# A change to a kernel

A Trainium2 kernel in raw Bass. Each change is traced through the code before it is run; then its result is given, and at the end why.

## The inputs

From the reference program:

~~~python
kernel_name = 'mk_xattn_ffn_d4_seqx_r8_e48c22'
~~~

The reference program's inputs, by name, type and shape:

~~~text
x: float32 [128, 64, 128]
ctx_1024: float32 [128, 64, 128]
mask_Bx1xSxS2_ff0: float32 [128, 1, 64, 64]
mask_SxS2_bk1: bool [64, 64]
L0_xattn_w_q: float32 [128, 128]
L0_xattn_w_k: float32 [128, 128]
L0_xattn_w_v: float32 [128, 128]
L0_xattn_w_o: float32 [128, 128]
L0_ffn_W: float32 [128, 128]
L0_ffn_Wp: float32 [32, 128]
L0_ffn_bp: float32 [32]
L0_ffn_sim: float32 [32, 4]
L0_ffn_temp: float32 [1]
L0_ffn_Wd0: float32 [1, 128]
L0_ffn_Wu0: float32 [128, 1]
L0_ffn_Wd1: float32 [2, 128]
L0_ffn_Wu1: float32 [128, 2]
L0_ffn_Wd2: float32 [4, 128]
L0_ffn_Wu2: float32 [128, 4]
L0_ffn_Wd3: float32 [8, 128]
L0_ffn_Wu3: float32 [128, 8]
L1_xattn_Wq: float32 [128, 128]
L1_xattn_Wk: float32 [128, 128]
L1_xattn_Wv: float32 [128, 128]
L1_xattn_bv: float32 [128]
L1_xattn_Wo: float32 [128, 128]
L1_xattn_bo: float32 [128]
L1_ffn_gate_w: float32 [16, 128]
L1_ffn_w1: float32 [16, 128, 64]
L1_ffn_w3: float32 [16, 128, 64]
L1_ffn_w2: float32 [16, 64, 128]
L2_xattn_wo_w: float32 [128, 128]
L2_xattn_wo_b: float32 [128]
L2_ffn_W_r: float32 [128, 128]
L2_ffn_W_k: float32 [128, 128]
L2_ffn_W_v: float32 [128, 128]
L2_ffn_mu_r: float32 [128]
L2_ffn_mu_k: float32 [128]
L3_xattn_Wq: float32 [128, 128]
L3_xattn_bq: float32 [128]
L3_xattn_Wk: float32 [128, 128]
L3_xattn_bk: float32 [128]
L3_xattn_Wv: float32 [128, 128]
L3_xattn_bv: float32 [128]
L3_xattn_Wo: float32 [128, 128]
L3_xattn_bo: float32 [128]
L3_ffn_wqkv: float32 [2, 128, 1536]
L3_ffn_q_scale: float32 [2, 64]
L3_ffn_k_scale: float32 [2, 64]
L3_ffn_wo: float32 [2, 512, 128]
L3_ffn_ln_g: float32 [2, 128]
L3_ffn_ln_b: float32 [2, 128]
L3_ffn_w1: float32 [2, 128, 682]
L3_ffn_b1: float32 [2, 682]
L3_ffn_w2: float32 [2, 341, 128]
L3_ffn_b2: float32 [2, 128]
~~~

## The kernel

This version passes the check below. Parts that the changes do not touch are left out, as marked.

~~~python
from contextlib import ExitStack
import numpy as np
import concourse.bass as bass
from concourse import mybir
F32 = mybir.dt.float32
ACT = mybir.ActivationFunctionType
ALU = mybir.AluOpType
AX = mybir.AxisListType.X
P = 128
S = 64
NSEQ = 128
TILES = NSEQ * S // P
GT = 4
GROUPS = TILES // GT
GTOK = GT * P
GSEQ = GTOK // S
HEADS = 16
HD = P // HEADS
PAIRS = HEADS // 2
RG = 2
RH = HEADS // RG
RP = P // RG
VC = HD + 1
LN_EPS = 1e-5
LN_EXP = "natural_log_exp_and_others"
PROJ, RANKS = 32, (1, 2, 4, 8)
NLR, RSUM = len(RANKS), sum(RANKS)
# ... lines 28 to 31 left out
LHEADS, LD, LPAIRS = 8, 64, 4
INNER = LHEADS * LD
HALF = LD // 2
DEPTH = 2
# ... lines 36 to 42 stand in the diff
q_in_psum qk_in_psum qk_turned qt_ready r0_ready rec_ready relu_done r_in_psum root_steps rotated
route_in_psum router_copied scored shift_loaded shifted sig silu_done squared summed carried
# ... lines 45 to 47 left out
class Signal:
    def __init__(self, sem):
        self.sem, self.base, self.per, self.ahead = sem, 0, 0, 0
    def opens(self, per, ahead=0):
        self.per, self.ahead = per, ahead
# ... lines 53 to 55 left out
    def at(self, g, k):
        return g * self.per + (self.base + k)
def build_program(nc, w, x_in, ctx_t, mask_l2, mask_l3, out):
    with ExitStack() as ctx:
        def sb(name, shape, dt=F32):
            return ctx.enter_context(nc.sbuf_tensor(name, shape, dt))
        signals = {}
        def signal(name, per=0, ahead=0):
            if name not in signals:
                assert per == 0 or name in GROUP_SIGNALS, name
                signals[name] = Signal(ctx.enter_context(nc.semaphore(name)))
            signals[name].opens(per, ahead)
            return signals[name]
        def close_stage(groups=GROUPS):
# ... lines 70 to 77 left out
        attn_w = {n: sb("w_" + n, [P, P]) for n in (
            "L0_q", "L0_k", "L0_v", "L0_o", "L1_q", "L1_k", "L1_v", "L1_o", "L2_o",
            "L3_q", "L3_k", "L3_v", "L3_o")}
        row_bias = {n: sb("b_" + n, [P, P]) for n in ("L1_o", "L2_o", "L3_o")}
        col_bias = {n: sb("b_" + n, [P, 1]) for n in ("L1_v", "L3_v", "L3_q", "L3_k")}
# ... lines 83 to 87 left out
        kblk = [sb(f"kblk{i}", [P, RH, GTOK]) for i in range(2)]
        big_flat = sb("big_flat", [P, 5 * INNER])
        q_t = [sb(f"q_t{i}", [P, GTOK]) for i in range(2)]
        k_t = sb("k_t", [P, GTOK])
        v2 = [sb(f"v2{i}", [P, GSEQ, PAIRS, 2, VC]) for i in range(2)]
        x_norm = sb("x_norm", [P, GT, P])
        x_norm_t = sb("x_norm_t", [P, GTOK])
# ... lines 95 to 103 left out
        stats_all = sb("stats_all", [P, TILES, 6])
        mean_all, gap_all, dev_all, log_all, root_all, work_all, rstd_all = (
# ... lines 106 to 110 left out
        wide = [t[:, :, :].rearrange("p a b -> p (a b)")[:, i * GTOK:(i + 1) * GTOK]
# ... lines 112 to 132 left out
        rot_base = sb("rot_base", [P, 4, LD])
        rot = [sb(f"rot{l}", [P, 4, LD]) for l in range(DEPTH)]
# ... lines 135 to 141 left out
        masks = {n: sb("mask_16_" + n, [P, S], mybir.dt.bfloat16) for n in ("L1", "L3", "causal")}
# ... lines 143 to 150 left out
        floored = sb("floored", [P, 2 * LHEADS, 2])
# ... lines 152 to 154 left out
        ps_o = ctx.enter_context(nc.psum_tensor("ps_o", [P, 512], F32))
        ps_pj = ctx.enter_context(nc.psum_tensor("ps_pj", [P, 512], F32))
        carried = signal("carried", GT)
        loaded = signal("loaded")
        loaded_late = signal("loaded_late")
        zeroed = signal("zeroed")
        marked = signal("marked")
        drawn = signal("drawn")
        blanked = [signal("blanked0"), signal("blanked1")]
        picks_32 = probs[0][:, :, :].rearrange("p h k -> p (h k)")
# ... lines 165 to 171 stand in the diff
        late_loads += [(w_low[n][:, :], w["low_" + n]) for n in ("W", "Wp", "sim", "bp", "temp")]
        late_loads += [(w_route[:, 0:PROJ], w["low_WpT"]), (w_route[:, PROJ + NLR:ROUTE], w["low_Wd"]),
                       (w_up[0:RSUM, :], w["low_Wu"]), (w_gate[:, :], w["moe_gate"]), (w_1[:, :, :], w["moe_1"]),
                       (w_3[:, :, :], w["moe_3"]), (w_2[:, :, :], w["moe_2"])]
        late_loads += [(w_mix[n][:, :], w["mix_" + n]) for n in "rkv"]
        late_loads += [(mu[n][:, :], w["mu_" + n]) for n in "rk"]
        late_loads += [(rot_base[:, :, :], w["rot"]), (rot_scale[:, :, :, :], w["rot_scale"])]
# ... lines 179 to 183 left out
        def zero_keys_and_values(eng, i):
            blank = blanked[i]
            eng.memset(v2[i][:, :, :, :, :], 0.0).then_inc(blank.sem, 1)
            for j in range(2):
                eng.wait_ge(blank.sem, 1 + j)
# ... lines 189 to 205 stand in the diff
                    dve.memset(row_bias[n][:, :], 0.0).then_inc(zeroed.sem, 1)
                dve.memset(ones[:, :], 1.0).then_inc(zeroed.sem, 1)
                dve.memset(minus_half[:, :], -0.5).then_inc(marked.sem, 1)
                dve.memset(w_up[:, :], 0.0).then_inc(zeroed.sem, 1)
                dve.memset(gates[:, :, :], 0.0).then_inc(zeroed.sem, 1)
                zero_keys_and_values(dve, 0)
                for part_, s in zip(x_chunks, x_loaded):
                    dve.wait_ge(s.sem, 16)
                    for t in range(part_.start, part_.stop):
                        dve.bn_stats(stats_all[:, t, :], x[:, t, :]).then_inc(carried.sem, 1)
                dve.wait_ge(loaded.sem, 16 * len(loads))
                dve.tensor_scalar(masks["L3"][:, :], mask_l3_in[:, :], -NEG, NEG, ALU.mult, ALU.add)\
# ... lines 218 to 223 left out
            def _(pool):
# ... lines 225 to 230 left out
                pool.affine_select(out=ident[:, :], in_=ident[:, :], compare_op=ALU.not_equal, fill=1.0,
                                   base=0, pattern=[[-1, P]], channel_multiplier=1).then_inc(drawn.sem, 1)
                pool.wait_ge(drawn.sem, 2)
                pool.memset(mask_l1_sb[:, :], 0.0).then_inc(drawn.sem, 1)
                for b in range(2):
                    rows = mask_l1_sb[b * S:(b + 1) * S, :]
                    pool.wait_ge(drawn.sem, 3 + 2 * b)
                    pool.affine_select(out=rows, in_=rows, compare_op=ALU.is_gt, fill=NEG,
                                       base=0, pattern=[[-1, S]], channel_multiplier=1)\
# ... lines 240 to 244 left out
                for b in range(2):
                    rows = causal[b * S:(b + 1) * S, :]
                    pool.wait_ge(drawn.sem, 8 + b)
                    pool.affine_select(out=rows, in_=rows, compare_op=ALU.is_ge, fill=NEG,
                                       base=0, pattern=[[-1, S]], channel_multiplier=1)\
# ... lines 250 to 254 left out
                for k in range(3):
                    pool.affine_select(out=picks, in_=picks, compare_op=ALU.not_equal, fill=1.0, base=-EXPERTS * k,
                                       pattern=[[-2, EC], [-1, 2], [0, INTER]], channel_multiplier=1)\
# ... lines 258 to 264 stand in the diff
        bn_done = signal("bn_done")
        var_ready = signal("var_ready")
# ... lines 267 to 272 left out
        added = signal("added")
        chain_all = signal("chain_all")
# ... lines 275 to 316 left out
        def all_variances(dve):
            step = Steps(dve, chain_all, 0)
            dve.wait_ge(carried.sem, carried.base)
            step(dve.tensor_tensor(mean_all[:, :], stats_all[:, :, 1], stats_all[:, :, 4], ALU.add))
            step(dve.tensor_tensor(gap_all[:, :], stats_all[:, :, 1], stats_all[:, :, 4], ALU.subtract))
            step(dve.tensor_tensor(dev_all[:, :], stats_all[:, :, 2], stats_all[:, :, 5], ALU.add))
            step(dve.tensor_scalar(mean_all[:, :], mean_all[:, :], 0.5, None, ALU.mult))
            step(dve.tensor_tensor(gap_all[:, :], gap_all[:, :], gap_all[:, :], ALU.mult))
            step(dve.tensor_scalar(dev_all[:, :], dev_all[:, :], 1.0 / P, LN_EPS, ALU.mult, ALU.add))
            step(dve.scalar_tensor_tensor(out=dev_all[:, :], in0=gap_all[:, :], scalar=0.25, in1=dev_all[:, :],
                                          op0=ALU.mult, op1=ALU.add))
        def all_roots(act):
            act.wait_ge(chain_all.sem, chain_all.at(0, 7))
            act.activation(log_all[:, :], dev_all[:, :], ACT.Ln).then_inc(roots_all.sem, 1)
            act.wait_ge(roots_all.sem, roots_all.at(0, 1))
            act.activation(root_all[:, :], log_all[:, :], ACT.Exp, scale=-0.5).then_inc(roots_all.sem, 1)
        def all_newton(dve):
            step = Steps(dve, chain_all, 0, 7)
            dve.wait_ge(roots_all.sem, roots_all.at(0, 2))
            step(dve.tensor_tensor(work_all[:, :], root_all[:, :], root_all[:, :], ALU.mult))
            step(dve.tensor_tensor(work_all[:, :], work_all[:, :], dev_all[:, :], ALU.mult))
            step(dve.tensor_scalar(work_all[:, :], work_all[:, :], -0.5, 1.5, ALU.mult, ALU.add))
            step(dve.tensor_tensor(rstd_all[:, :], root_all[:, :], work_all[:, :], ALU.mult))
        def open_all():
            chain_all.opens(0, 11)
            roots_all.opens(0, 2)
# ... lines 343 to 402 left out
        def run_tiles(eng, body):
            for g in range(-1, 1):
                body(g)
            with eng.Fori(1, GROUPS - 1) as g:
                body(g)
            body(GROUPS - 1)
        def has(g):
            return not isinstance(g, int) or 0 <= g < GROUPS
        def wait_past(eng, s, g, k):
# ... lines 412 to 418 stand in the diff
            masked = mask_per_seq is not None
            open_front(GT, norm=False, carry=True)
            c_loaded = signal("c_loaded", 16)
            m_loaded = signal("m_loaded", 64 if masked else 0)
            k_placed = signal("k_placed", 16 * HEADS)
            k_in_psum = signal("k_in_psum", 1 if project else 0)
            kt_ready = signal("kt_ready", 1 if project else 0)
# ... lines 426 to 433 left out
            exp_ready = signal("exp_ready", GT)
# ... lines 435 to 442 left out
            bias_added = signal("bias_added", 1 if bv is not None else 0)
            bias_made = signal("bias_made_" + name)
            q_signal = qt_ready if project else xt_ready
# ... lines 446 to 451 stand in the diff
                @block.sync
                def _(sp):
                    def load(g, par):
                        wait_past(sp, v_in_psum, g - 1, 0)
                        sp.sem_inc(sp_turn.sem, 1)
                        wait_past(sp, c_loaded, g, 0)
                        sp.sem_inc(sp_turn.sem, 1)
                        src = ctx_t[:, bass.ds(g * GTOK, GTOK)].rearrange("p (b k) -> p b k", k=S)
                        sp.dma_start(ci[par][:, :, 0, :], src).then_inc(c_loaded.sem, 16)
                        if masked:
                            wait_past(sp, scored, g - 1, 0)
                            sp.sem_inc(sp_turn.sem, 1)
                            wait_past(sp, m_loaded, g, 0)
                            sp.sem_inc(sp_turn.sem, 1)
                            for c in range(RG):
                                for b in range(2):
                                    sp.dma_start(mask2[par][c * S:(c + 1) * S, :, b, :],
                                                 mask_per_seq[b * S:(b + 1) * S, bass.ds(g * GT, GT), :])\
                                      .then_inc(m_loaded.sem, 16)
                    def place_keys(g, par):
                        if project:
                            sp.wait_ge(kt_ready.sem, kt_ready.at(g, 1))
                            sp.sem_inc(sp_turn.sem, 1)
                        else:
                            sp.wait_ge(c_loaded.sem, c_loaded.at(g, 16))
                            sp.sem_inc(sp_turn.sem, 1)
                            wait_past(sp, k_placed, g, 0)
                            sp.sem_inc(sp_turn.sem, 1)
                        wait_past(sp, scored, g - 1, 0)
                        sp.sem_inc(sp_turn.sem, 1)
                        src = k_t[:, :] if project else ci[par][:, :, 0, :]
                        for h in range(HEADS):
                            rows = slice(h * HD, (h + 1) * HD)
                            dst = kblk[par][rows, h % RH, :]
# ... lines 486 to 501 stand in the diff
                        pool.wait_ge(x_norm_ready.sem, x_norm_ready.at(g, GT))
                        pool.sem_inc(pool_turn.sem, 1)
                        rows = x[:, bass.ds(g * GT, GT), :]
                        pool.tensor_tensor(rows, rows, out_bias[name][:, :].unsqueeze(1).broadcast_to([P, GT, P]),
                                           ALU.add).then_inc(bias_added.sem, 1)
                    pool.wait_ge(bias_made.sem, 3)
                    run_pipeline(pool, body, 0)
                @block.vector
                def _(dve):
                    def values_even(g, par):
                        dve.wait_ge(v_in_psum.sem, v_in_psum.at(g, 1))
                        wait_past(dve, summed, g - 1, 0)
                        src = ps_pj[0:S, :].rearrange("p (b r d) -> p b r d", b=GSEQ, d=HD)
                        dve.tensor_copy(v2[par][0:S, :, :, 0, 0:HD], src).then_inc(v_even.sem, 1)
# ... lines 516 to 592 left out
                    all_variances(dve)
                    all_newton(dve)
                    if bv is not None:
                        dve.tensor_copy(o[:, :, :].rearrange("p h d -> p (h d)"), bv[:, 0:1].broadcast_to([P, P]))\
                           .then_inc(bias_made.sem, 1)
                    run_pipeline(dve, body, 2)
                @block.scalar
# ... lines 600 to 606 stand in the diff
                        if bk is None:
                            act.activation(k_t[:, :], ps_pj[:, :], ACT.Copy).then_inc(kt_ready.sem, 1)
                        else:
                            act.activation(k_t[:, :], ps_pj[:, :], ACT.Identity, bias=bk[:, 0:1])\
                               .then_inc(kt_ready.sem, 1)
                    def values_odd(g, par):
                        act.wait_ge(v_in_psum.sem, v_in_psum.at(g, 1))
                        wait_past(act, summed, g - 1, 0)
                        src = ps_pj[S:P, :].rearrange("p (b r d) -> p b r d", b=GSEQ, d=HD)
                        act.activation(v2[par][S:P, :, :, 1, 0:HD], src, ACT.Copy).then_inc(v_odd.sem, 1)
                    def x_transposed(g, par):
                        act.wait_ge(xt_in_psum.sem, xt_in_psum.at(g, 1))
                        if project:
                            wait_past(act, q_in_psum, g, 0)
                            act.activation(x_norm_t[:, :], ps_pj[:, :], ACT.Copy).then_inc(xt_ready.sem, 1)
# ... lines 622 to 677 left out
                    all_roots(act)
                    if bv is not None:
                        act.wait_ge(bias_made.sem, 2)
                        act.activation(out_bias[name][:, :], projected, ACT.Copy).then_inc(bias_made.sem, 1)
                    run_pipeline(act, body, 2)
# ... lines 683 to 688 stand in the diff
                            pe.wait_ge(c_loaded.sem, c_loaded.at(g, 16))
                            pe.matmul(ps_pj[:, :], wk[:, :], ci[par][:, :, 0, :], start=True, stop=True)\
                              .then_inc(k_in_psum.sem, 1)
                    def turn_x(g):
                        if project:
                            pe.wait_ge(kt_ready.sem, kt_ready.at(g, 1))
# ... lines 695 to 709 left out
                    def scores(g, u, par):
# ... lines 711 to 717 left out
                        bank = ps_scores[u % 2]
                        plain = mask is None and not masked
                        for c in range(0 if plain else RG):
                            rows = slice(c * RP, (c + 1) * RP)
                            for b in range(2):
                                dst = bank[b * S:(b + 1) * S, c, :]
# ... lines 724 to 832 left out
        class Steps:
            def __init__(self, eng, sig, g, k=0):
                self.eng, self.sig, self.g, self.k = eng, sig, g, k
            def __call__(self, ins):
                self.k += 1
                ins.then_inc(self.sig.sem, 1)
                self.eng.wait_ge(self.sig.sem, self.sig.at(self.g, self.k))
# ... lines 840 to 844 left out
        def prepare_low_rank():
# ... lines 846 to 848 left out
            root_, work = small["c"][:, 0, 0:NLR], small["d"][:, 0, 0:NLR]
            temp = w_low["temp"]
            with nc.Block() as block:
                @block.vector
                def _(dve):
# ... lines 854 to 873 left out
                def _(act):
                    act.preload_act_table_set(LN_EXP)
                    act.wait_ge(prep.sem, prep.at(0, 2))
                    act.activation(temp[:, :], temp[:, :], ACT.Exp).then_inc(prep_act.sem, 1)
                    act.wait_ge(prep.sem, prep.at(0, 5))
                    act.activation(work, nrm, ACT.Ln).then_inc(prep_act.sem, 1)
                    act.wait_ge(prep_act.sem, 2)
                    act.activation(root_, work, ACT.Exp, scale=-0.5).then_inc(prep_act.sem, 1)
                @block.tensor
                def _(pe):
                    pe.wait_ge(prep.sem, prep.at(0, 4))
                    pe.matmul(ps_pj[:, 0:NLR], ones[0:PROJ, :], sq[0:PROJ, :], start=True, stop=True)\
                      .then_inc(prep_pe.sem, 1)
                    pe.wait_ge(prep.sem, prep.at(0, 12))
                    pe.matmul(ps_pj[:, 0:NLR], w_low["Wp"][:, :], sim[:, :], start=True, stop=True)\
                      .then_inc(prep_pe.sem, 1)
                    pe.matmul(ps_o[:, 0:PROJ], wide[0][0:PROJ, 0:P], ident[0:PROJ, 0:PROJ], start=True, stop=True)
                    pe.matmul(ps_o[:, PROJ:PROJ + NLR], wide[0][0:PROJ, 0:P], sim[:, :], start=True, stop=True)\
                      .then_inc(prep_pe.sem, 1)
        def low_rank_experts():
            open_front(1, norm=False, carry=True)
            route_in_psum = signal("route_in_psum", 1)
            chain = signal("chain", 25)
# ... lines 897 to 899 left out
            expo_ready = signal("expo_ready", 1)
            gates_ready = signal("gates_ready", NLR)
# ... lines 902 to 908 stand in the diff
                        if not first:
                            pe.wait_ge(xt_ready.sem, xt_ready.at(g - 1, 1))
                        transpose_x(pe, g)
                        pe.wait_ge(xt_ready.sem, xt_ready.at(g, 1))
                        if not first:
                            pe.wait_ge(chain.sem, chain.at(g - 1, 1))
# ... lines 915 to 919 left out
                    def base(g, par):
                        pe.wait_ge(added.sem, added.at(g, 0))
# ... lines 922 to 924 left out
                    def up(g):
# ... lines 926 to 931 left out
                        for u in range(GT):
                            last = pe.matmul(ps_o[:, u * P:(u + 1) * P], gates_t[:, u * P:(u + 1) * P],
                                             w_up[:, :], start=False, stop=True, skip_group_check=True)
                        last.then_inc(y_done.sem, 1)
                    def body(g, par, ahead, ahead2):
                        base(g, par)
# ... lines 938 to 943 stand in the diff
                @block.scalar
                def _(act):
                    act.preload_act_table_set(LN_EXP)
                    def route_exps(g):
                        act.wait_ge(norm_ready.sem, norm_ready.at(g, 1))
                        act.activation(tiny["b"][:, :], tiny["a"][:, :], ACT.Ln).then_inc(root_steps.sem, 1)
# ... lines 950 to 953 left out
                        act.activation(small["b"][:, :, 0:NLR], small["a"][:, :, 0:NLR], ACT.Exp)\
                           .then_inc(expo_ready.sem, 1)
                    def body(g, par, ahead, ahead2):
                        act.wait_ge(gates_in_psum.sem, gates_in_psum.at(g, 1))
                        act.wait_ge(y_done.sem, y_done.at(g, 0))
                        act.activation(gates_t[:, :], ps_pt[:, 1, :], ACT.Copy).then_inc(gates_t_ready.sem, 1)
                        if ahead:
                            route_exps(g + 1)
# ... lines 962 to 967 stand in the diff
                    run_groups_2(act, body)
                @block.vector
                def _(dve):
                    def col(t, i):
                        return small[t][:, :, i]
                    def choose(g, more):
                        step = Steps(dve, chain, g)
# ... lines 975 to 1037 left out
        def mixture():
            open_front(1, norm=False, carry=True)
            CH = 20
# ... lines 1041 to 1043 left out
            chain = signal("chain", CH)
# ... lines 1045 to 1047 left out
            expo_ready = signal("expo_ready", 1)
# ... lines 1049 to 1055 left out
            mixed = signal("mixed", EC, SLOTS)
            bank_g = [ps_scores[i][:, 0, :] for i in range(2)]
# ... lines 1058 to 1064 stand in the diff
                    def router(g, par):
                        pe.wait_ge(xt_ready.sem, xt_ready.at(g, 1))
                        for u in range(GT):
                            last = pe.matmul(ps_pj[:, u * EXPERTS:(u + 1) * EXPERTS],
# ... lines 1069 to 1118 left out
                def _(act):
# ... lines 1120 to 1150 left out
                def _(dve):
# ... lines 1152 to 1170 left out
                    def choose(g):
                        step = Steps(dve, chain, g, 3)
                        src, at = "e", 1
                        for dst in ("f", "g", "f", "g"):
# ... lines 1175 to 1177 left out
                            src, at = dst, 2 * at
# ... lines 1179 to 1212 left out
                    def body(g, par, ahead, ahead2):
# ... lines 1214 to 1228 left out
                        dve.tensor_tensor(flat, ps_o[:, :], flat, ALU.add).then_inc(added.sem, 1)
# ... lines 1230 to 1238 left out
                        combine(0, c)
                    run_groups_2(dve, body)
# ... lines 1241 to 1247 stand in the diff
            v_done = signal("v_done", 1)
            sig = signal("sig", 1)
            gated_v = signal("gated_v", 1)
# ... lines 1251 to 1253 left out
            bank_v = ps_o[:, :]
            k_act, gate = wide[0:2], wide[2:4]
            w_now = {"k": wide[4][:, 0:P], "r": wide[4][:, P:2 * P]}
# ... lines 1257 to 1263 stand in the diff
                        pe.wait_ge(xt_ready.sem, xt_ready.at(g, 1))
                        wait_past(pe, relu_done, g - 1, 0)
# ... lines 1266 to 1268 left out
                        pe.matmul(out_k, w_past["k"], past, start=False, stop=True).then_inc(k_in_psum.sem, 1)
                    def gates_in(g, par):
                        pe.wait_ge(xt_ready.sem, xt_ready.at(g, 1))
                        wait_past(pe, sig, g - 1, 0)
                        pe.sem_inc(pe_turn.sem, 1)
                        for b in range(GSEQ):
                            dst = bank_r[par][(b % 2) * S:(b % 2 + 1) * S, b // 2 * P:(b // 2 + 1) * P]
# ... lines 1276 to 1278 left out
                    def values(g, par):
                        pe.wait_ge(squared.sem, squared.at(g, 1))
                        wait_past(pe, gated_v, g, 0)
# ... lines 1282 to 1288 left out
                    def body(g, par):
                        if has(g):
                            values(g, par)
                        if has(g + 2):
                            turn(g + 2)
                        if has(g + 1):
# ... lines 1295 to 1305 stand in the diff
                        wait_past(act, r_in_psum, g - 1, 0)
                        act.activation(padded[par][:, :, 1:S + 1],
                                       ps_pj[:, :].rearrange("p (b t) -> p b t", t=S), ACT.Copy)\
                           .then_inc(xt_ready.sem, 1)
                    def clamp(g, par):
                        act.wait_ge(k_in_psum.sem, k_in_psum.at(g, 1))
                        wait_past(act, v_done, g - 1, 0)
                        act.activation(k_act[par], bank_k[par], ACT.Relu).then_inc(relu_done.sem, 1)
                    def gates_of(g, par):
                        act.wait_ge(r_in_psum.sem, r_in_psum.at(g, 1))
                        wait_past(act, added, g - 1, 0)
# ... lines 1317 to 1327 left out
                def _(pool):
                    def square(g, par):
                        pool.wait_ge(relu_done.sem, relu_done.at(g, 1))
                        pool.sem_inc(pool_turn.sem, 1)
                        pool.tensor_tensor(k_act[par], k_act[par], k_act[par], ALU.mult).then_inc(squared.sem, 1)
                    run_pipeline(pool, square, 0)
                @block.vector
                def _(dve):
# ... lines 1336 to 1362 left out
        def load_shifted(sp, g, par):
            half = P // 2
            rows = bass.ds(g * GT, GT)
            sp.dma_start(hi[par][:, :, 0:half], x[:, rows, 0:half]).then_inc(shift_loaded.sem, 16)
# ... lines 1367 to 1375 stand in the diff
                    load_shifted(sp, g + 1, 0)
            sp.wait_ge(first_rows.sem, 4)
            run_tiles(sp, body)
        def move_shifted(sp, last=False):
            def fetch(g, par):
                sp.dma_start(parked[par], out[:, bass.ds(g * GT, GT), :]).then_inc(fetched.sem, 16)
            def body(g, par):
                if not has(g + 2):
                    return
                if has(g):
                    sp.wait_ge(xt_in_psum.sem, xt_in_psum.at(g, 1))
                    sp.sem_inc(sp_turn.sem, 1)
                wait_past(sp, shift_loaded, g + 1, shift_loaded.per if has(g + 1) else 0)
                sp.sem_inc(sp_turn.sem, 1)
                load_shifted(sp, g + 2, par)
                if last:
                    if has(g):
                        sp.wait_ge(biased.sem, biased.at(g, biased.per))
                        sp.sem_inc(sp_turn.sem, 1)
                    wait_past(sp, fetched, g + 1, 16 if has(g + 1) else 0)
                    sp.sem_inc(sp_turn.sem, 1)
                    fetch(g + 2, par)
            sp.wait_ge(first_rows.sem, 4)
            run_pipeline(sp, body, 2)
        result_out = signal("result_out")
        biased = signal("biased")
# ... lines 1402 to 1484 stand in the diff
            shift_loaded.opens(3 * 16)
            qk_in_psum = signal("qk_in_psum", GT)
# ... lines 1487 to 1495 left out
            qk_copied = signal("qk_copied", GT)
# ... lines 1497 to 1500 left out
            exp_ready = signal("exp_ready", GT)
            sums_ready = signal("sums_ready", GT)
            rec_ready = signal("rec_ready", GT)
            p_scaled = signal("p_scaled", GT)
# ... lines 1505 to 1517 left out
            def wait_tile(eng, s, g, t, done=None):
                each = s.per // GT
                wait_past(eng, s, g, each * t + (each if done is None else done))
            def has_tile(g, t):
                return not isinstance(g, int) or 0 <= g * GT + t < TILES
# ... lines 1523 to 1529 stand in the diff
                        return q_t[0][:, t % GT * P:(t % GT + 1) * P]
                    def transpose_window(g):
# ... lines 1532 to 1782 left out
        def gated_mlp(l):
            NC = len(HC)
# ... lines 1785 to 1796 left out
            with nc.Block() as block:
                @block.sync
                def _(sp):
                    move_shifted(sp, last)
# ... lines 1801 to 1823 left out
                def _(act):
                    act.preload_act_table_set("gelu_and_others")
                    def copy_normed(g, par, wait_use):
                        act.wait_ge(xt_in_psum.sem, xt_in_psum.at(g, 1))
                        if wait_use:
                            act.wait_ge(a_in_psum.sem, a_in_psum.at(g - 1, 0))
                        act.activation(q_t[par][:, :], ps_pj[:, :], ACT.Identity, scale=ln_gb[l][:, 0:1],
                                       bias=ln_gb[l][:, 1:2]).then_inc(xt_ready.sem, 1)
                    def body(g, par, ahead):
                        for c, (at, m) in enumerate(HC):
                            act.wait_ge(g_in_psum.sem, g_in_psum.at(g, c + 1))
                            act.wait_ge(y_done.sem, y_done.at(g, 0))
                            act.activation(wide[3 + c][0:m, :], bank_g[c % 2][0:m, :], ACT.Gelu,
                                           bias=b_up1[l][0:m, NC + c:NC + c + 1]).then_inc(gelu_done.sem, 1)
                        if ahead:
                            copy_normed(g + 1, 1 - par, True)
                    copy_normed(0, 0, False)
                    run_groups(act, body)
# ... lines 1842 to 1872 left out
                def _(dve):
# ... lines 1874 to 1881 left out
                    def body(g, par):
# ... lines 1883 to 1896 left out
                        if now:
# ... lines 1898 to 1900 left out
                            dve.tensor_tensor(flat, ps_o[:, :], flat, ALU.add).then_inc(added.sem, 1)
# ... lines 1902 to 1906 left out
        v_rows = kblk[0][:, :, :].rearrange("p h t -> p (h t)")[:, 0:GT * INNER]
        flat_parts = kblk[1][:, :, :].rearrange("p h t -> p (h t)")
# ... lines 1909 to 1911 left out
        def wait_for_late_loads():
            with nc.Block() as block:
# ... lines 1914 to 1920 stand in the diff
        cross_attention("L1", 1.0 / np.sqrt(HD), mask=masks["L1"])
# ... lines 1922 to 1929 stand in the diff
            gated_mlp(l)
def rotary_tables():
    half = np.arange(0, LD, 2, dtype=np.float32)
    t = np.arange(S, dtype=np.float32)
    freqs = t[:, None] * (np.float32(1) / np.float32(10000) ** (half / np.float32(LD)))[None, :]
    freqs = np.concatenate([freqs, freqs], axis=1)
    base = (half + np.float32(0.4 * LD)) / np.float32(1.4 * LD)
    scale = base[None, :] ** ((t - S // 2) / np.float32(S // 2))[:, None]
    scale = np.concatenate([scale, scale], axis=1)
# ... lines 1939 to 1945 left out
        for c, (at, m) in enumerate(HC):
# ... lines 1947 to 1950 left out
    for c, (at, m) in enumerate(HC):
# ... lines 1952 to 2002 left out
~~~

## The check

Each version is built for the chip and then run in the instruction-level simulator with its race detector on. The run must end, and the outputs must be finite and agree with the reference within bounds. A version can fail by a data race, a semaphore race, a deadlock, NaN or inf, wrong values, a read of memory that it has not written, or a refusal by the build. The simulator fills memory that was never written with NaN and refuses most reads of bytes that still belong to an earlier tile. The race detector takes semaphore waits and drains, with what follows from them, as order. Queue order serves between TensorE's matmuls and transposes, except in the row-tile case below; on another engine it does not order a compute instruction's write after an earlier compute instruction's read, whatever the distance. It also counts as data races, when nothing orders them, two engines on one PSUM bank and 32-partition quadrant, reads included; two matmuls from different row tiles of one tiling mode into one bank and quadrant; and two Pool instructions in which different Q7 cores both read or both write the same 16 partitions, the cores being counted from each operand's start partition. A wait on an engine's compute instruction covers its earlier compute instructions. Most reads of SBUF or PSUM bytes last written under another tensor's name are refused, padding included.

## Change 1, to the kernel above

~~~diff
--- before.py
+++ after.py
@@ -36,7 +36,7 @@
 HID = 341
 HC = [(c * P, min(P, HID - c * P)) for c in range((HID + P - 1) // P)]
 GROUP_SIGNALS = """
-gated_v biased fetched qk_copied p_scaled bias_added a_in_psum added blended bn_done c_loaded chain damped exp_ready expo_ready g_in_psum gated
+gated_v mk_in_psum biased fetched qk_copied p_scaled bias_added a_in_psum added blended bn_done c_loaded chain damped exp_ready expo_ready g_in_psum gated
 gates_in_psum gates_ready gates_t_ready gelu_done hidden_in_psum k_in_psum k_placed
 kt_ready l_newton l_root l_squared ln_ready logit_ready lv_in_psum m_loaded max_ready
 mixed newton norm_ready norms o_ready ot_in_psum ot_ready picked products pt_ready pt_low
@@ -165,7 +165,7 @@
         x_chunks = [slice(i * TILES // 4, (i + 1) * TILES // 4) for i in range(4)]
         x_loaded = [signal(f"x_loaded{i}") for i in range(4)]
         loads = [(mask_l3_in[0:S, :], mask_l3), (mask_l3_in[S:P, :], mask_l3)]
-        loads += [(attn_w[n][:, :], w[n]) for n in attn_w if n.startswith("L0")]
+        loads += [(attn_w[n][:, :], w[n]) for n in attn_w if n.startswith("L0") and n != "L0_k"]
         late_loads = [(attn_w[n][:, :], w[n]) for n in attn_w if not n.startswith("L0")]
         late_loads += [(row_bias[n][0:1, :], w["b" + n]) for n in row_bias]
         late_loads += [(col_bias[n][:, :], w["b" + n]) for n in col_bias]
@@ -189,17 +189,73 @@
                 eng.memset(v2[i][j * S:(j + 1) * S, :, :, j, HD:VC], 1.0).then_inc(blank.sem, 1)
             eng.wait_ge(blank.sem, 3)
             eng.memset(kblk[i][:, :, :], 0.0).then_inc(blank.sem, 1)
+        class KeysAhead:
+            def __init__(self, name, groups=2, project=True):
+                self.name, self.groups, self.projects = name, groups, project
+                self.room = [wide[5], x_norm_t[:, :]][0:groups]
+                self.bank = [ps_pj[:, :], ps_o[:, :]][0:groups]
+                self.read = signal("ctx_ahead_" + name)
+                self.in_psum, self.copied = signal("k_in_psum"), signal("kt_ready")
+                self.placed = signal("k_placed")
+            def load(self, sp):
+                for i, room in enumerate(self.room):
+                    sp.dma_start(room, ctx_t[:, i * GTOK:(i + 1) * GTOK]).then_inc(self.read.sem, 16)
+            def project(self, pe):
+                if not self.projects:
+                    return
+                pe.wait_ge(self.read.sem, 16 * self.groups)
+                for room, bank in zip(self.room, self.bank):
+                    pe.matmul(bank, attn_w[self.name + "_k"][:, :], room, start=True, stop=True)\
+                      .then_inc(self.in_psum.sem, 1)
+            def copy(self, act):
+                if not self.projects:
+                    return
+                bias = col_bias.get(self.name + "_k")
+                for i, (room, bank) in enumerate(zip(self.room, self.bank)):
+                    act.wait_ge(self.in_psum.sem, self.in_psum.base + i + 1)
+                    if bias is None:
+                        act.activation(room, bank, ACT.Copy).then_inc(self.copied.sem, 1)
+                    else:
+                        act.activation(room, bank, ACT.Identity, bias=bias[:, 0:1]).then_inc(self.copied.sem, 1)
+            def banks_free(self, pe):
+                if self.projects:
+                    pe.wait_ge(self.copied.sem, self.copied.base + self.groups)
+            def place(self, sp):
+                if not self.projects:
+                    sp.wait_ge(self.read.sem, 16 * self.groups)
+                for i, room in enumerate(self.room):
+                    if self.projects:
+                        sp.wait_ge(self.copied.sem, self.copied.base + i + 1)
+                    if i:
+                        sp.wait_ge(self.placed.sem, self.placed.base + 16 * HEADS)
+                    for h in range(HEADS):
+                        rows = slice(h * HD, (h + 1) * HD)
+                        sp.dma_start(kblk[i][rows, h % RH, :], room[rows]).then_inc(self.placed.sem, 16)
+                sp.wait_ge(self.placed.sem, self.placed.base + 16 * HEADS * self.groups)
+            def run(self, sp):
+                self.load(sp)
+                self.place(sp)
+        key_weight = signal("key_weight")
+        keys_ahead = KeysAhead("L0", 1)
         with nc.Block() as block:
             @block.sync
             def _(sp):
+                sp.dma_start(attn_w["L0_k"][:, :], w["L0_k"]).then_inc(key_weight.sem, 16)
+                keys_ahead.load(sp)
                 for part_, s in zip(x_chunks, x_loaded):
                     sp.dma_start(x[:, part_, :], x_in[:, part_, :]).then_inc(s.sem, 16)
                 for dst, src in loads:
                     sp.dma_start(dst, src).then_inc(loaded.sem, 16)
-                sp.wait_ge(zeroed.sem, len(row_bias) + 3)
-                for dst, src in late_loads:
-                    sp.dma_start(dst, src).then_inc(loaded_late.sem, 16)
+                sp.wait_ge(blanked[0].sem, 4)
+                keys_ahead.place(sp)
                 sp.wait_ge(loaded.sem, 16 * len(loads))
+            @block.tensor
+            def _(pe):
+                pe.wait_ge(key_weight.sem, 16)
+                keys_ahead.project(pe)
+            @block.scalar
+            def _(act):
+                keys_ahead.copy(act)
             @block.vector
             def _(dve):
                 for n in row_bias:
@@ -258,7 +314,9 @@
                         .then_inc(drawn.sem, 1)
                     pool.wait_ge(drawn.sem, 12 + k)
         carried.closes(GROUPS)
+        loaded.base = 16 * len(loads)
         sp_turn = signal("sp_turn")
+        in_out = signal("in_out")
         pool_turn = signal("pool_turn")
         dve_turn = signal("dve_turn")
         pe_turn = signal("pe_turn")
@@ -412,7 +470,7 @@
             value = s.at(g, k)
             if not isinstance(value, int) or value > s.base:
                 eng.wait_ge(s.sem, value)
-        def cross_attention(name, scale, mask=None, mask_per_seq=None, project=True, relu=False):
+        def cross_attention(name, scale, mask=None, mask_per_seq=None, project=True, relu=False, ahead=2, park=False):
             wq, wk, wv, wo = (attn_w.get(f"{name}_{n}", ident) for n in "qkvo")
             bv, bo = col_bias.get(name + "_v"), row_bias.get(name + "_o")
             bq, bk = col_bias.get(name + "_q"), col_bias.get(name + "_k")
@@ -446,6 +504,8 @@
             accumulated = ps_o[:, 0:HEADS * VC].rearrange("p (h c) -> p h c", c=VC)
             projected = ps_o[:, 384:384 + P]
             value_weights = wv[:, :].rearrange("p (r j d) -> p r j d", j=2, d=HD)
+            def in_advance(g):
+                return isinstance(g, int) and g < ahead
             def scores_of(u):
                 return ps_scores[u % 2].rearrange("p c (h k) -> p (c h) k", k=S)
             with nc.Block() as block:
@@ -486,16 +546,29 @@
                             if not project:
                                 dst = dst.rearrange("p (b k) -> p b k", k=S)
                             sp.dma_start(dst, src[rows]).then_inc(k_placed.sem, 16)
+                    def keep_rows(g):
+                        sp.wait_ge(added.sem, added.at(g, GT))
+                        sp.sem_inc(sp_turn.sem, 1)
+                        rows = bass.ds(g * GT, GT)
+                        sp.dma_start(out[:, rows, :], x[:, rows, :]).then_inc(in_out.sem, 16)
                     def body(g, par):
                         if has(g + 2):
                             if not project:
                                 wait_past(sp, k_placed, g + 1, 0)
                                 sp.sem_inc(sp_turn.sem, 1)
                             load(g + 2, par)
-                            place_keys(g + 2, par)
+                            if not in_advance(g + 2):
+                                place_keys(g + 2, par)
+                        if park and has(g - 1):
+                            keep_rows(g - 1)
                     run_pipeline(sp, body, 2)
+                    if park:
+                        keep_rows(GROUPS - 1)
                 @block.gpsimd
                 def _(pool):
+                    if name == "L0":
+                        for dst, src in late_loads:
+                            pool.dma_start(dst, src).then_inc(loaded_late.sem, 16)
                     if bv is None:
                         return
                     def body(g, par):
@@ -600,7 +673,7 @@
                 def _(act):
                     act.preload_act_table_set(LN_EXP)
                     def keys(g):
-                        if not project:
+                        if not project or in_advance(g):
                             return
                         act.wait_ge(k_in_psum.sem, k_in_psum.at(g, 1))
                         wait_past(act, k_placed, g, 0)
@@ -683,6 +756,8 @@
                 @block.tensor
                 def _(pe):
                     def project_k(g, par):
+                        if in_advance(g):
+                            return
                         wait_past(pe, v_even, g, 0)
                         wait_past(pe, v_odd, g, 0)
                         if project:
@@ -902,7 +977,11 @@
             gates_in_psum = signal("gates_in_psum", 1)
             gates_t_ready = signal("gates_t_ready", 1)
             y_done = signal("y_done", 1)
+            keys_ahead = KeysAhead("L1")
             with nc.Block() as block:
+                @block.sync
+                def _(sp):
+                    keys_ahead.run(sp)
                 @block.tensor
                 def _(pe):
                     def turn_and_route(g, par, first=False):
@@ -938,6 +1017,8 @@
                         up(g)
                         if ahead2:
                             turn_and_route(g + 2, par)
+                    keys_ahead.project(pe)
+                    keys_ahead.banks_free(pe)
                     turn_and_route(0, 0, True)
                     turn_and_route(1, 1)
                     run_groups_2(pe, body)
@@ -962,6 +1043,7 @@
                         if ahead2:
                             copy_x_transposed(act, g + 2, par, y_done, y_done.at(g, 1))
                     all_roots(act)
+                    keys_ahead.copy(act)
                     copy_x_transposed(act, 0, 0, None, 0)
                     copy_x_transposed(act, 1, 1, None, 0)
                     route_exps(0)
@@ -1058,7 +1140,11 @@
             bank_u = [ps_scores[i][:, 1, :] for i in range(2)]
             bank_s = [ps_pt[:, i, :] for i in range(2)]
             hid = wide[0:SLOTS]
+            keys_ahead = KeysAhead("L2", project=False)
             with nc.Block() as block:
+                @block.sync
+                def _(sp):
+                    keys_ahead.run(sp)
                 @block.tensor
                 def _(pe):
                     pe.sem_inc(mixed.sem, SLOTS)
@@ -1241,7 +1327,7 @@
             close_stage()
         def channel_mix():
             open_front(1, norm=False, carry=True)
-            k_in_psum = signal("k_in_psum", 1)
+            k_in_psum = signal("mk_in_psum", 1)
             r_in_psum = signal("r_in_psum", 1)
             relu_done = signal("relu_done", 1)
             squared = signal("squared", 1)
@@ -1257,7 +1343,11 @@
             w_past = {"k": wide[4][:, 2 * P:3 * P], "r": wide[4][:, 3 * P:4 * P]}
             padded = [t[:, :, :, :].rearrange("p b j k -> p (b j k)")[:, 0:GSEQ * (S + 1)]
                       .rearrange("p (b t) -> p b t", t=S + 1) for t in ci]
+            keys_ahead = KeysAhead("L3")
             with nc.Block() as block:
+                @block.sync
+                def _(sp):
+                    keys_ahead.run(sp)
                 @block.tensor
                 def _(pe):
                     def keys(g, par):
@@ -1295,11 +1385,14 @@
                             gates_in(g + 1, 1 - par)
                         if has(g + 2):
                             keys(g + 2, par)
+                    keys_ahead.project(pe)
+                    keys_ahead.banks_free(pe)
                     pe.wait_ge(mix_ready.sem, 8)
                     run_pipeline(pe, body, 2)
                 @block.scalar
                 def _(act):
                     all_roots(act)
+                    keys_ahead.copy(act)
                     act.preload_act_table_set("sigmoid_and_others")
                     def place(g, par):
                         act.wait_ge(xt_in_psum.sem, xt_in_psum.at(g, 1))
@@ -1367,9 +1460,9 @@
             for b in range(2):
                 sp.dma_start(hi[par][b * S + 1:(b + 1) * S, :, half:P],
                              x[b * S:(b + 1) * S - 1, rows, half:P]).then_inc(shift_loaded.sem, 16)
-        def move_window(sp):
+        def move_window(sp, there):
             def body(g):
-                if has(g + 1):
+                if has(g + 1) and not (isinstance(g, int) and g + 1 < there):
                     if has(g):
                         sp.wait_ge(xt_in_psum.sem, xt_in_psum.at(g, 1))
                         sp.sem_inc(sp_turn.sem, 1)
@@ -1402,83 +1495,64 @@
         fetched = signal("fetched")
         first_rows = signal("first_rows")
         tables = signal("tables")
-        def prepare_layers():
+        parked = [t[:, :].rearrange("p (u c) -> p u c", u=GT) for t in (k_t, x_norm_t)]
+        def normalise_residual():
+            open_all()
+            centred = signal("centred")
+            scaled = signal("scaled")
+            turned_mean = signal("turned_mean")
+            by_dve = list(range(TILES * 39 // 64))
+            by_act = list(range(len(by_dve), TILES))
             with nc.Block() as block:
+                @block.sync
+                def _(sp):
+                    sp.wait_ge(first_rows.sem, 4)
+                    sp.wait_ge(scaled.sem, GT)
+                    load_shifted(sp, 0, 0)
                 @block.gpsimd
                 def _(pool):
                     for i in range(2):
                         for b in range(2):
                             pool.memset(hi[i][b * S:b * S + 1, :, P // 2:P], 0.0).then_inc(first_rows.sem, 1)
-                @block.vector
-                def _(dve):
-                    dve.memset(floored[:, :, 1], 1e-24).then_inc(tables.sem, 1)
+                    pool.wait_ge(first_rows.sem, 4)
+                    pool.memset(floored[:, :, 1], 1e-24).then_inc(tables.sem, 1)
+                    done = 1
                     for l in range(DEPTH):
                         for a in range(2):
                             sc = rot_scale[:, l, a, :]
-                            dve.tensor_tensor(rot[l][:, 2 * a, :], rot_base[:, 2 * a, :], sc, ALU.mult)\
-                               .then_inc(tables.sem, 1)
+                            pool.wait_ge(tables.sem, done)
+                            pool.tensor_tensor(rot[l][:, 2 * a, :], rot_base[:, 2 * a, :], sc, ALU.mult)\
+                                .then_inc(tables.sem, 1)
+                            done += 1
                             for lo, hi_ in ((0, HALF), (HALF, 0)):
-                                dve.tensor_tensor(rot[l][:, 2 * a + 1, lo:lo + HALF],
-                                                  rot_base[:, 2 * a + 1, lo:lo + HALF],
-                                                  sc[:, hi_:hi_ + HALF], ALU.mult).then_inc(tables.sem, 1)
-        parked = [t[:, :].rearrange("p (u c) -> p u c", u=GT) for t in (k_t, x_norm_t)]
-        def normalise_residual():
-            in_out = signal("in_out")
-            all_chain = signal("all_chain")
-            all_root = signal("all_root")
-            centred = signal("centred")
-            scaled = signal("scaled")
-            mean_, gap_, dev_, log_, root_, work_ = (wide[1][:, i * TILES:(i + 1) * TILES] for i in range(6))
-            front, back = slice(0, TILES * 5 // 8), slice(TILES * 5 // 8, TILES)
-            with nc.Block() as block:
-                @block.sync
-                def _(sp):
-                    sp.dma_start(out, x[:, :, :]).then_inc(in_out.sem, 16)
-                    sp.wait_ge(in_out.sem, 16)
+                                pool.wait_ge(tables.sem, done)
+                                pool.tensor_tensor(rot[l][:, 2 * a + 1, lo:lo + HALF],
+                                                   rot_base[:, 2 * a + 1, lo:lo + HALF],
+                                                   sc[:, hi_:hi_ + HALF], ALU.mult).then_inc(tables.sem, 1)
+                                done += 1
                 @block.scalar
                 def _(act):
                     act.preload_act_table_set(LN_EXP)
-                    act.wait_ge(all_chain.sem, 7)
-                    act.activation(log_, dev_, ACT.Ln).then_inc(all_root.sem, 1)
-                    act.wait_ge(all_root.sem, 1)
-                    act.activation(root_, log_, ACT.Exp, scale=-0.5).then_inc(all_root.sem, 1)
-                @block.gpsimd
-                def _(pool):
-                    tiles = x[:, back, :]
-                    shape = [P, back.stop - back.start, P]
-                    pool.wait_ge(in_out.sem, 16)
-                    pool.wait_ge(all_chain.sem, 4)
-                    pool.tensor_tensor(tiles, tiles, mean_[:, back].unsqueeze(2).broadcast_to(shape), ALU.subtract)\
-                        .then_inc(centred.sem, 1)
-                    pool.wait_ge(centred.sem, 1)
-                    pool.wait_ge(all_chain.sem, 11)
-                    pool.tensor_tensor(tiles, tiles, root_[:, back].unsqueeze(2).broadcast_to(shape), ALU.mult)\
-                        .then_inc(centred.sem, 1)
+                    all_roots(act)
+                    act.wait_ge(turned_mean.sem, 1)
+                    act.wait_ge(in_out.sem, 16 * GROUPS)
+                    for t in by_act:
+                        act.activation(x[:, t, :], x[:, t, :], ACT.Identity, bias=gap_all[:, t:t + 1])\
+                           .then_inc(centred.sem, 1)
+                    act.wait_ge(chain_all.sem, chain_all.at(0, 11))
+                    for i, t in enumerate(by_act):
+                        act.wait_ge(centred.sem, i + 1)
+                        act.activation(x[:, t, :], x[:, t, :], ACT.Copy, scale=rstd_all[:, t:t + 1])\
+                           .then_inc(centred.sem, 1)
                 @block.vector
                 def _(dve):
-                    step = Steps(dve, all_chain, 0)
-                    dve.wait_ge(carried.sem, carried.base)
-                    step(dve.tensor_tensor(mean_, stats_all[:, :, 1], stats_all[:, :, 4], ALU.add))
-                    step(dve.tensor_tensor(gap_, stats_all[:, :, 1], stats_all[:, :, 4], ALU.subtract))
-                    step(dve.tensor_tensor(dev_, stats_all[:, :, 2], stats_all[:, :, 5], ALU.add))
-                    step(dve.tensor_scalar(mean_, mean_, 0.5, None, ALU.mult))
-                    step(dve.tensor_tensor(gap_, gap_, gap_, ALU.mult))
-                    step(dve.tensor_scalar(dev_, dev_, 1.0 / P, LN_EPS, ALU.mult, ALU.add))
-                    step(dve.scalar_tensor_tensor(out=dev_, in0=gap_, scalar=0.25, in1=dev_, op0=ALU.mult,
-                                                  op1=ALU.add))
-                    tiles = x[:, front, :]
-                    shape = [P, front.stop, P]
-                    dve.wait_ge(in_out.sem, 16)
-                    dve.tensor_tensor(tiles, tiles, mean_[:, front].unsqueeze(2).broadcast_to(shape), ALU.subtract)\
-                       .then_inc(scaled.sem, 1)
-                    dve.wait_ge(all_root.sem, 2)
-                    step(dve.tensor_tensor(work_, root_, root_, ALU.mult))
-                    step(dve.tensor_tensor(work_, work_, dev_, ALU.mult))
-                    step(dve.tensor_scalar(work_, work_, -0.5, 1.5, ALU.mult, ALU.add))
-                    step(dve.tensor_tensor(root_, root_, work_, ALU.mult))
-                    dve.wait_ge(scaled.sem, 1)
-                    dve.tensor_tensor(tiles, tiles, root_[:, front].unsqueeze(2).broadcast_to(shape), ALU.mult)\
-                       .then_inc(scaled.sem, 1)
+                    all_variances(dve)
+                    dve.tensor_scalar(gap_all[:, :], mean_all[:, :], -1.0, None, ALU.mult).then_inc(turned_mean.sem, 1)
+                    all_newton(dve)
+                    dve.wait_ge(in_out.sem, 16 * GROUPS)
+                    for t in by_dve:
+                        dve.tensor_scalar(x[:, t, :], x[:, t, :], mean_all[:, t:t + 1], rstd_all[:, t:t + 1],
+                                          ALU.subtract, ALU.mult).then_inc(scaled.sem, 1)
             close_stage()
         def local_attention(l):
             open_front(GT, norm=False)
@@ -1523,7 +1597,7 @@
             with nc.Block() as block:
                 @block.sync
                 def _(sp):
-                    move_window(sp)
+                    move_window(sp, 1 if l == 0 else 0)
                 @block.tensor
                 def _(pe):
                     def tokens(t):
@@ -1914,7 +1988,7 @@
                 @block.sync
                 def _(sp):
                     sp.wait_ge(loaded_late.sem, 16 * len(late_loads))
-        cross_attention("L0", 1.0 / np.sqrt(HD))
+        cross_attention("L0", 1.0 / np.sqrt(HD), ahead=1)
         wait_for_late_loads()
         prepare_low_rank()
         low_rank_experts()
@@ -1922,8 +1996,7 @@
         mixture()
         cross_attention("L2", 1.0, mask_per_seq=mask_l2, project=False, relu=True)
         channel_mix()
-        cross_attention("L3", 1.0 / np.sqrt(HD), mask=masks["L3"])
-        prepare_layers()
+        cross_attention("L3", 1.0 / np.sqrt(HD), mask=masks["L3"], park=True)
         normalise_residual()
         for l in range(DEPTH):
             local_attention(l)
~~~

### Trace

1. Hunks in order.
 - GROUP_SIGNALS gains `mk_in_psum`.
 - `loads` drops `L0_k`.
 - New `KeysAhead` uses rooms `wide[5]` and `x_norm_t`, banks `ps_pj` and `ps_o`, and signals `k_in_psum`, `kt_ready`, `k_placed`.
 - The prologue gains key work on SP, PE and ACT; the late loads leave SP and the `zeroed` wait goes.
 - `loaded.base` and `in_out` are set.
 - `cross_attention` gains `ahead` and `park`; early groups skip `place_keys`, `keys` and `project_k`; L0's Pool queue issues `late_loads`.
 - The three middle stages run `KeysAhead` for L1, L2 and L3.
 - `move_window` gains `there`. `prepare_layers` merges into `normalise_residual`, which is split over DVE and ACT.

2. Prologue keys, one group. SP loads `L0_k` (`key_weight` 16) and `wide[5]` (`ctx_ahead_L0` 16). PE waits for both and writes `ps_pj`; ACT waits `k_in_psum` base+1, copies, and increments `kt_ready`. SP waits `blanked[0]` 4: the v2 memset is 1, the two ones memsets 2 and 3, the `kblk[0]` memset 4. It then sends 16 DMAs and waits for 256. These printed operations are ordered. How `wide[5]` overlaps other tensors is in the omitted lines.

3. Late loads. Does the memset of `row_bias` and `w_up` still precede the load? The memsets are in the prologue block and the loads in L0's block; the passing code also hands `rot` tables and `floored` from block to block without a semaphore, so blocks separate them. Consumers come after `wait_for_late_loads`, which wants `16 * len(late_loads)`; the count is unchanged. Plain DMAs are legal from Pool.

4. Signal arithmetic for L1. In the low-rank stage `signal("kt_ready")` opens with per 0, so that stage contributes no per-group count to its base. `KeysAhead` makes two increments. In L1 `kt_ready.at(0,1)` is base+1, `at(1,1)` base+2, and group 2's own copy makes base+3. `k_placed` gets 512 early, and group 2 ends at base+768. In `channel_mix` the per-1 signal would have collided, and it is renamed `mk_in_psum`. L2 increments only `k_placed`, matching its per of 0 for the other two. The counts agree.

5. Placement in middle stages. Group 0 goes to `kblk[0]`, group 1 to `kblk[1]`, the same parity as `body(-2, 0)` and `body(-1, 1)`. `banks_free` holds PE until both copies are done in low rank and channel mix. L2 only copies by DMA, its room being contiguous `(b k)`, the same order as `ci`'s rearranged view. Use of `wide[5]` by mixture's `hid = wide[0:SLOTS]` depends on SLOTS, which is not printed.

6. The early return in `project_k`. It comes before `wait_past(pe, v_even, g, 0)` and `wait_past(pe, v_odd, g, 0)`. What did these guard? `values_even` and `values_odd` read `ps_pj[0:S]` and `ps_pj[S:P]` on DVE and ACT. The next PE write to `ps_pj` had been the next group's key matmul, behind these waits. For group 0 the values are the base and no wait is emitted. For group 1 in L1, L2 and L3 (`ahead=2`) they demanded that group 0's two value copies be finished.

7. Does a later line restore that order for group 1? `turn_x(1)` waits `kt_ready.at(1,1)`. Formerly ACT raised it after the key matmul, which followed both value waits, so it implied them. Now base+2 was reached in the previous stage, so the wait passes at once and carries no order with group 0's copies. The transposes go to `ps_pj`, since `x_transposed` reads `ps_pj` after `xt_in_psum`. PE can therefore write the bank while ACT is still copying partitions 64..127 of group 0's values, or DVE partitions 0..63. L2 is barer still: `turn_x` has no `kt_ready` wait when `project` is false, and the old `project_k` kept the value waits outside its `if project`, a sign that they alone guarded the bank there.

8. Could an unrelated wait cover it? A wait on `x_norm_ready` for group 1 might cover DVE's earlier `values_even(0)` if DVE issues in that order. It would not by itself cover ACT's `values_odd(0)`. Lines 695 to 709, and the PE body order, are omitted; an attention matmul waiting on `v_odd` between the two would close the gap, but none is printed. The Trainium skill's PSUM page says two engines in one bank and quadrant at once raise an error and are not arbitrated, so if nothing orders the two accesses they can conflict.

9. The same return skips `pe.wait_ge(c_loaded.sem, c_loaded.at(g, 16))`. The value matmul also reads `ci[par]`. L2 never took this wait in `project_k`, so the value projection may have its own; those lines are omitted. L0's group 0 would meet this one first if it does not.

10. L0 with `ahead=1`: only group 0 returns early, and group 1 still executes both value waits. The bank fault of step 7 is absent there.

11. Parking and normalising. `keep_rows(g)` waits `added.at(g, GT)` before sending rows to `out`; body(g) sends g-1 and the last group follows. That makes 16 DMAs and 256; DVE and ACT wait `16 * GROUPS` = 256 before changing x. `gap_all` is rewritten after step 7 of the chain has completed, and ACT waits `turned_mean`. ACT's second pass waits `chain_all.at(0, 11)` and `centred` i+1. DVE takes tiles 0..38, ACT 39..63.

12. First window. SP waits `scaled` 4, which are tiles 0..3, then loads `hi[0]`. `move_window(sp, 1)` skips group 0, so `shift_loaded` still totals 48 per group. Pool waits `tables` at `done`, counting 1 to 13. All Pool operands are SBUF.

13. Weighing. Counts, parking and normalisation trace cleanly. The removed value waits leave group 1's transpose into `ps_pj` unordered, on the printed lines, with group 0's value copies, first in L1. A hidden wait could rescue it, so certainty is limited. The forecast is a data race on that PSUM bank.

Verdict before the run: it fails with a data race (chance of passing: 35 in 100).

### Result

The version passed the check. It also gave the right result on a Trainium2 chip.

## Why change 1 passed

A near version failed with a data race:

~~~text
RaceCondition: Serialization hazard (Pool instruction with Q7 core 0 writing SBUF partitions 64-79 then Pool instruction with Q7 core 4 writing SBUF partitions 64-79): the earlier instruction is Pool instruction #125 and engine Pool is only synchronized with Pool instructions through #121 when the current instruction issues; two Q7 cores both reading, or both writing, the same 16 SBUF partitions at the same time can corrupt data and hang the Pool engine (seen on trn2 hardware). Make the Pool engine wait for the earlier instruction's completion before it issues the current one.
Earlier instruction:
[cut]
~~~

From that version to this one:

~~~diff
--- before.py
+++ after.py
@@ -1515,14 +1515,20 @@
                         for b in range(2):
                             pool.memset(hi[i][b * S:b * S + 1, :, P // 2:P], 0.0).then_inc(first_rows.sem, 1)
+                    pool.wait_ge(first_rows.sem, 4)
                     pool.memset(floored[:, :, 1], 1e-24).then_inc(tables.sem, 1)
+                    done = 1
                     for l in range(DEPTH):
                         for a in range(2):
                             sc = rot_scale[:, l, a, :]
+                            pool.wait_ge(tables.sem, done)
                             pool.tensor_tensor(rot[l][:, 2 * a, :], rot_base[:, 2 * a, :], sc, ALU.mult)\
                                 .then_inc(tables.sem, 1)
+                            done += 1
                             for lo, hi_ in ((0, HALF), (HALF, 0)):
+                                pool.wait_ge(tables.sem, done)
                                 pool.tensor_tensor(rot[l][:, 2 * a + 1, lo:lo + HALF],
                                                    rot_base[:, 2 * a + 1, lo:lo + HALF],
                                                    sc[:, hi_:hi_ + HALF], ALU.mult).then_inc(tables.sem, 1)
+                                done += 1
                 @block.scalar
                 def _(act):
~~~

The near version broke in the Pool block of `normalise_residual`. `pool.memset(hi[i][b * S:b * S + 1, :, P // 2:P], 0.0)` starts at partition 0 or 64. Q7 cores are counted from the operand's start, so the two memsets at partition 64 run on core 0. The next instruction, `pool.memset(floored[:, :, 1], 1e-24)`, starts at partition 0, so core 4 writes 64-79. The bytes differ, but the check counts two cores writing the same 16 partitions as a data race.

`pool.wait_ge(first_rows.sem, 4)` closes it: four memsets raise the semaphore by one each. The near version lacked that line, and its message gives exactly core 0 then core 4 on 64-79. The pair is likely the last `hi` memset and the `floored` memset; #125 with Pool synchronized through #121 fits four unwaited memsets. The rule is in the check and the message. The Trainium skill's GPSIMD page agrees that consecutive Pool instructions are no barrier between cores.

The later `tables` waits are not what this message asks for: `floored`, `rot`, `rot_base` and `rot_scale` operands all start at partition 0, so core k keeps its partitions. A version with only the `first_rows` wait was not run.

Before the change, the four memsets were the Pool's only work in `prepare_layers`; `floored` and the tables were on DVE.

The trace in hindsight. Step 12 went by the risky place. It noted "All Pool operands are SBUF" and the `tables` waits, but never took the start partitions of `hi[i][b * S:b * S + 1, ...]` and `floored[:, :, 1]` through the check's core-counting rule. Doing so shows core 0 against core 4 and gives `pool.wait_ge(first_rows.sem, 4)` its purpose. Its count is also off: twelve `tensor_tensor` calls wait for 1 to 12; 13 is only the final value of `tables`.

Steps 6 to 8 saw rightly that `project_k` now skips the waits on `v_even` and `v_odd`. Step 7, and step 13 with its forecast, then treated the absence of a printed replacement as a fault, although step 8 itself found the PE order and lines of `turn_x` omitted. The printed lines supported an open question, not a data race. The run reported none on `ps_pj`, so the passing version does not have that fault under the check; which line orders it is not printed. The `c_loaded` question of step 9 stands the same way. Step 3 also leaned on a hand-over of `rot` and `floored` "without a semaphore" that the printed lines do not show: their writers raise `tables`, and their readers are left out.

To carry over. When work moves onto the Pool queue beside instructions on partition slices, count the Q7 cores from each operand's start partition and look for a completion wait or a drain wherever different cores then both read or both write the same 16 partitions, even if the bytes are disjoint.
